# A change to a kernel

A Trainium2 kernel in raw Bass. Each change is traced through the code before it is run; then its result is given, and at the end why.

## The inputs

From the reference program:

~~~python
kernel_name = 'mk_adj_ffn_d1_adj_r2_6c1e4a'
~~~

The reference program's inputs, by name, type and shape:

~~~text
x: float32 [2048, 512]
adj: float32 [2048, 2048]
L0_gnn_W_seq: float32 [512, 512]
L0_gnn_a1: float32 [32]
L0_gnn_a2: float32 [32]
L0_gnn_W_out: float32 [512, 512]
L0_gnn_b_out: float32 [512]
L0_ffn_g1: float32 [512]
L0_ffn_w_qkv: float32 [512, 1536]
L0_ffn_w_o: float32 [512, 512]
L0_ffn_g2: float32 [512]
L0_ffn_w_router: float32 [512, 8]
L0_ffn_w1: float32 [8, 512, 1024]
L0_ffn_w2: float32 [8, 1024, 512]
~~~

## The kernel

This version passes the check below. Parts that the changes do not touch are left out, as marked.

~~~python
from contextlib import ExitStack
import concourse.bass as bass
import numpy as np
from concourse import mybir
F32 = mybir.dt.float32
F32R = mybir.dt.float32r
BF16 = mybir.dt.bfloat16
I32 = mybir.dt.int32
U32 = mybir.dt.uint32
ALU = mybir.AluOpType
ACT = mybir.ActivationFunctionType
AX = mybir.AxisListType.X
ds = bass.ds
P = 128
N, D = 2048, 512
T = N // P
KD = D // P
H, DH = 16, 32
LN_EPS, RMS_EPS = 1e-5, 1e-6
ALPHA = 0.2
BANK = 512
# ... lines 22 to 29 left out
    def sb(self, name, shape, dt=F32):
        return self.ctx.enter_context(self.nc.sbuf_tensor(f"{self.name}_{name}", shape, dt))
# ... lines 32 to 35 left out
        self.eng, self.sem, self.n = eng, sem, 0
# ... lines 37 to 43 left out
def stage_sequence(nc, sem, keep, x, adj, w_seq, a1, a2):
    seq, adjT, s1, s2 = keep["seq"], keep["adjT"], keep["s1"], keep["s2"]
    with Stage(nc, "a") as st:
        X = keep["V"]
        xT = st.sb("xT", [P, KD, N])
# ... lines 49 to 58 left out
        ps_t = [st.ps(f"t{i}", [P, BANK]) for i in range(2)]
        ps_s = [st.ps(f"s{i}", [P, BANK]) for i in range(2)]
# ... lines 61 to 71 left out
        ident, ident_b = keep["ident"], keep["ident_b"]
        consts = keep["consts_ready"]
        with nc.Block() as block:
# ... lines 75 to 153 left out
            def _(pe):
# ... lines 155 to 164 left out
                def turn(t):
                    r = t % 2
                    pe.wait_ge(adj_ready[r], t // 2 + 1)
                    if t >= 2:
                        pe.wait_ge(stored[r], t // 2)
                    for j in range(T):
                        mm = pe.transpose(ps_a[r][:, j * P:(j + 1) * P], adj_b[r][:, j * P:(j + 1) * P], ident_b[:, :])
                    mm.then_inc(turned[r], 1)
# ... lines 173 to 192 left out
def stage_factors(nc, sem, keep, uac_dram):
    s1, s2, ident = keep["s1"], keep["s2"], keep["ident"]
    fB, fD, bias, Dp = (keep[n] for n in ("B", "D", "bias", "Dp"))
    with Stage(nc, "f") as st:
# ... lines 197 to 204 left out
        rows = st.sb("rows", [P, 6, P])
# ... lines 206 to 271 left out
def stage_masks(nc, sem, keep, uac_dram, near_dram):
# ... lines 273 to 275 left out
    with Stage(nc, "m") as st:
# ... lines 277 to 280 left out
        R = work[:, :].rearrange("p (t c) -> p t c", t=T)
        U, V = st.sb("U", [P, BANK]), work[:, 0:BANK]
        S = [st.sb(f"S{i}", [P, T, SPLITS, C], BF16) for i in range(2)]
# ... lines 284 to 295 left out
        setup, link = sem("m_setup"), sem("m_link")
# ... lines 297 to 308 left out
        with nc.Block() as block:
# ... lines 310 to 326 left out
            def _(sp):
                def row(n, h):
# ... lines 329 to 381 left out
            def _(dve):
# ... lines 383 to 432 left out
                def near_scale(c):
# ... lines 434 to 436 left out
                    cut = slice(c * BANK, (c + 1) * BANK)
# ... lines 438 to 469 left out
            def _(pe):
# ... lines 471 to 489 left out
                for h in range(H):
# ... lines 491 to 497 left out
                    for j in range(T):
                        n = h * T + j
                        first, last = j == 0, j == T - 1
# ... lines 501 to 521 left out
def stage_gnn_output(nc, sem, keep, x, w_out, b_out, g1, xe_dram):
    hT, X1, xgT, mv, rstd, ident = (keep[n] for n in ("hT", "X1", "xgT", "mv", "rstd", "ident"))
    with Stage(nc, "o") as st:
# ... lines 525 to 534 left out
        ps_t = [st.ps(f"t{i}", [P, BANK]) for i in range(2)]
        ps_s = [st.ps(f"s{i}", [P, BANK]) for i in range(2)]
# ... lines 537 to 539 left out
        ve_ready, sd_ready, y_ready, ms_ready, xg_ready, t_full, t_ready = (
# ... lines 541 to 633 left out
EXPERTS, FFN, TOP, CAP = 8, 1024, 2, 640
ROWS = 3 * DH
NC = N // BANK
def stage_qkv(nc, sem, keep, w_qkv, cos, sin, parts_dram):
    xgT, V = keep["xgT"], keep["V"]
    with Stage(nc, "q") as st:
        W = st.sb("w", [P, KD, 3 * D])
        C, S = st.sb("cos", [P, N]), st.sb("sin", [P, N])
        raw = [st.sb(f"raw{i}", [P, BANK]) for i in range(2)]
        swap = [st.sb(f"swap{i}", [P, BANK]) for i in range(2)]
        turn = [st.sb(f"turn{i}", [P, BANK]) for i in range(2)]
# ... lines 645 to 651 left out
        sent = [sem(f"q_sent{i}") for i in range(2)]
        jobs = [(m, g, c) for m in range(2) for g in range(KD) for c in range(NC)]
        with nc.Block() as block:
            @block.sync
            def _(sp):
# ... lines 657 to 661 left out
                for n, (m, g, c) in enumerate(jobs):
                    sp.wait_ge(parts_ready, n + 1)
                    for z, part in enumerate((hi, lo)):
                        sp.dma_start(parts_dram[2 * m + z, g * P:(g + 1) * P, c * BANK:(c + 1) * BANK],
                                     part[n % 2][:, :].bitcast(F32)).then_inc(sent[n % 2], 16)
                for r in range(2):
                    sp.wait_ge(sent[r], 32 * len(jobs) // 2)
# ... lines 669 to 691 left out
            def _(act):
                for t in range(T):
                    act.wait_ge(full, t + 1)
                    act.activation(V[:, t, :], ps[t % 4][:, :], ACT.Copy).then_inc(v_done, 1)
                for n in range(len(jobs)):
# ... lines 697 to 700 left out
                    act.activation(raw[n % 2][:, :], ps[n % 4][:, :], ACT.Copy).then_inc(raw_ready, 1)
# ... lines 702 to 711 left out
            def _(dve):
                lk = Link(dve, link)
                dve.wait_ge(t_in, 32)
                for n, (m, g, c) in enumerate(jobs):
# ... lines 716 to 721 left out
                    if n >= 2:
                        dve.wait_ge(sent[r], 32 * (n // 2))
                    lk(dve.tensor_copy(hi[r][:, :], swap[r][:, :]))
                    dve.tensor_tensor(lo[r][:, :], swap[r][:, :], hi[r][:, :].bitcast(F32), ALU.subtract).then_inc(parts_ready, 1)
def stage_attention(nc, sem, keep, parts_dram, o_dram):
    V, ident, ident_b = keep["V"], keep["ident"], keep["ident_b"]
    SCALE = float(DH) ** -0.5
    BIG = -1e30
    QUADS, G = H // 4, 4
    STEPS = [(c, kt, max(0, kt - 4 * c) * P) for c in range(NC) for kt in range(4 * c + 4)]
    NS = len(STEPS)
    BEGIN = {c: min(s for s in range(NS) if STEPS[s][0] == c) for c in range(NC)}
    END = {c: max(s for s in range(NS) if STEPS[s][0] == c) for c in range(NC)}
# ... lines 735 to 741 stand in the diff
            mine.insert(LATE, ("turn", c - 1))
        ENTRIES += mine
    ENTRIES.append(("turn", NC - 1))
    NE = len(ENTRIES)
    LAST_OF = {c: max(i for i, (kind, p) in enumerate(ENTRIES) if kind == "piece" and p[1] // 4 == c) for c in range(NC)}
    FIRST_OF = {c: min(i for i, (kind, p) in enumerate(ENTRIES) if kind == "piece" and p[1] // 4 == c) for c in range(NC)}
    HALF = NS // 2
    def even(s, s0, s1, n0, n1):
        return n0 + (n1 - n0) * (s + 1 - s0) // (s1 - s0)
    AHEAD = 16 + 1 + 32 + 1 + 32
# ... lines 752 to 758 stand in the diff
        return even(min(s, HALF), 0, HALF + 1, AHEAD, NE)
    def next_until(q, s):
# ... lines 761 to 775 stand in the diff
        triq, trik = st.sb("triq", [P, P], BF16), st.sb("trik", [P, P], BF16)
        rm = st.sb("rm", [P, G, T, NC])
        m = st.sb("m", [P, G, 4])
        mT = st.sb("mT", [4 * G, P], F32R)
        out = [st.sb(f"out{i}", [P, BANK]) for i in range(2)]
        den = [st.sb(f"den{i}", [P, BANK]) for i in range(2)]
        ps_s = st.ps("s", [P, G, BANK])
        ps_o, ps_d = st.ps("o", [P, BANK]), st.ps("d", [P, BANK])
# ... lines 784 to 789 stand in the diff
        exp_done = [sem(f"t_exp{z}") for z in range(2)]
        summed = [sem(f"t_summed{z}") for z in range(2)]
        pv_done, den_done, o_copied, d_copied, entry_full, entry_read, m_ready, mT_ready, setup, link = (
            sem("t_" + n) for n in ("pv", "dend", "o_copied", "d_copied", "ef", "er", "m_ready", "mTr", "setup", "link"))
        o_sent = [sem(f"t_o_sent{i}") for i in range(2)]
        d_sent = [sem(f"t_d_sent{i}") for i in range(2)]
# ... lines 796 to 826 stand in the diff
                    cut = slice(c * BANK, (c + 1) * BANK)
                    sp.wait_ge(o_copied, u + 1)
                    for h in range(G):
                        row = (q * G + h) * OUT
                        sp.dma_start(o_dram[row:row + DH, cut], out[u % 2][h * DH:(h + 1) * DH, :]).then_inc(o_sent[u % 2], 16)
                    sp.wait_ge(d_copied, u + 1)
# ... lines 833 to 844 stand in the diff
                        load_q(q + 1, 0)
                    store(q, 0)
                    maxima(q, 2)
                    if more:
                        load_q(q + 1, 1)
                    store(q, 1)
                    maxima(q, 3)
                    if more:
                        load_q(q + 1, 2)
                    store(q, 2)
                    if more:
                        maxima(q + 1, 0)
                        maxima(q + 1, 1)
                        load_q(q + 1, 3)
                    if q + 2 < QUADS:
                        load_k(q + 2)
                    store(q, 3)
                for i in range(2):
                    sp.wait_ge(o_sent[i], 64 * QUADS * NC // 2)
                    sp.wait_ge(d_sent[i], 64 * QUADS * NC // 2)
            @block.gpsimd
            def _(pool):
# ... lines 867 to 877 stand in the diff
                    if k >= 1:
                        pool.wait_ge(den_done, k)
                    for z in range(2):
                        pool.wait_ge(exp_done[z], a + 2)
                        two = slice(2 * z, 2 * z + 2)
                        if wide < off:
                            pool.tensor_copy(total[:, two, wide:off], E[a % 3][:, two, wide:off]).then_inc(summed[z], 1)
                        pool.tensor_tensor(total[:, two, off:BANK], E[a % 3][:, two, off:BANK],
                                           E[(a + 1) % 3][:, two, off:BANK], ALU.add).then_inc(summed[z], 1)
            def denominators_out(act, u):
                q, c = divmod(u, NC)
                act.wait_ge(den_done, (q * NS + END[c] + 1) // 2)
                if u >= 2:
                    act.wait_ge(d_sent[u % 2], 64 * (u // 2))
                act.activation(den[u % 2][:, :], ps_d[:, :], ACT.Copy).then_inc(d_copied, 1)
            @block.scalar
            def _(act):
                for n in range(QUADS * NS):
                    q, s = divmod(n, NS)
                    c, kt, off = STEPS[s]
                    for z in range(2):
# ... lines 899 to 902 left out
                        two = slice(2 * z, 2 * z + 2)
                        act.activation(E[n % 3][:, two, off:BANK], ps_s[:, two, off:BANK], ACT.Exp,
                                       scale=SCALE).then_inc(exp_done[z], 1)
                    if n >= 3 and (n - 3) % NS in END.values():
                        u = (n - 3) // NS * NC + STEPS[(n - 3) % NS][0]
                        denominators_out(act, u)
                denominators_out(act, QUADS * NC - 1)
# ... lines 910 to 918 stand in the diff
                    dve.wait_ge(pv_done, q * NS + END[c] + 1)
# ... lines 920 to 925 stand in the diff
                    if kind == "turn":
                        c = what
                        u = q * NC + c
                        if u >= 1:
                            dve.wait_ge(m_in[(u - 1) % NC], 64 * ((u - 1) // NC + 1))
                        lk(dve.tensor_copy(mT[:, :], ps_m[i % 2][0:4 * G, 0:P]))
                        dve.sem_inc(mT_ready, 1)
                        dve.sem_inc(entry_read, 1)
                        return
                    h, t, ch, w = what
                    dve.tensor_reduce(rm[:, h, t, ch:ch + 1], ps_m[i % 2][:, 0:w], AX, ALU.max).then_inc(entry_read, 1)
                    c = t // 4
                    if i == LAST_OF[c]:
                        dve.wait_ge(entry_read, q * NE + i + 1)
                        lk(dve.tensor_reduce(m[:, :, :], rm[:, :, 4 * c:4 * c + 4, 0:c + 1], AX, ALU.max))
                        lk(dve.tensor_scalar(m[:, :, :], m[:, :, :], -1.0, None, ALU.mult))
                        dve.sem_inc(m_ready, 1)
                own, coming = START, 0
                for i in range(START):
# ... lines 945 to 965 stand in the diff
                    kind, what = ENTRIES[i]
                    n = q * NE + i
                    if kind == "turn":
                        pe.wait_ge(m_ready, q * NC + what + 1)
                        if n >= 2:
                            pe.wait_ge(entry_read, n - 1)
                        pe.transpose(ps_m[i % 2][0:4 * G, 0:P], m[:, :, :].rearrange("p h t -> p (h t)"),
                                     ident[:, :]).then_inc(entry_full, 1)
                        return
# ... lines 975 to 990 stand in the diff
                def scores(n, z):
                    q, s = divmod(n, NS)
# ... lines 993 to 1004 stand in the diff
                def values(n):
                    q, s = divmod(n, NS)
                    c, kt, off = STEPS[s]
                    if kt == 0 and n:
                        pe.wait_ge(o_copied, q * NC + c)
                    for z in range(2):
                        pe.wait_ge(exp_done[z], n + 1)
                    for h in range(G):
                        mm = pe.matmul(ps_o[h * DH:(h + 1) * DH, off:BANK], V[:, kt, (q * G + h) * DH:(q * G + h + 1) * DH],
                                       E[n % 3][:, h, off:BANK], start=(kt == 0), stop=(kt == 4 * c + 3))
                    mm.then_inc(pv_done, 1)
                def denominators(k):
                    q, s = divmod(2 * k, NS)
                    c, kt, off = STEPS[s]
                    last = kt == 4 * c + 2
                    if kt == 0 and k:
                        pe.wait_ge(d_copied, q * NC + c)
                    for z in range(2):
                        pe.wait_ge(summed[z], SUMS[k + 1])
                    for h in range(G):
# ... lines 1025 to 1031 stand in the diff
                for z in range(2):
                    scores(0, z)
                for q in range(QUADS):
# ... lines 1035 to 1050 stand in the diff
                                done += 1
                            while coming < later and done < goal:
# ... lines 1053 to 1058 stand in the diff
    X1, Z, mv, rstd, prob, ident = (keep[n] for n in ("X1", "Z", "mv", "rstd", "prob", "ident"))
    with Stage(nc, "r") as st:
        W, Wr = st.sb("w", [P, KD, D]), st.sb("wr", [P, KD, EXPERTS])
        oT = st.sb("oT", [P, KD, N])
        share = st.sb("share", [P, H * N // P])
        by = [st.sb(f"by{c}", [P, KD, BANK]) for c in range(2)]
# ... lines 1065 to 1072 left out
        ps_t = [st.ps(f"t{i}", [P, BANK]) for i in range(2)]
        ps_l = st.ps("l", [P, BANK])
        o_in = [sem(f"r_o_in{c}") for c in range(NC)]
        by_in = [sem(f"r_by_in{c}") for c in range(2)]
        den_in, share_ready, share_out, o_ready = (sem("r_" + n) for n in ("den_in", "share", "share_out", "o_ready"))
        w_in, link, full, y_ready, ms_ready, ve_ready, sd_ready, z_ready, zT_full, zT_ready = (
            sem("r_" + n) for n in ("w_in", "link", "full", "y", "ms", "ve", "sd", "z", "zTf", "zTr"))
        lg_full, res_ready, res_out, shifted, exp_done = (sem("r_" + n) for n in ("lg", "res", "res_out", "shift", "exp"))
        with nc.Block() as block:
            @block.sync
            def _(sp):
                ov = o_dram.rearrange("(h d) n -> h d n", d=DH + 1)
                sp.dma_start(share[:, :], ov[:, DH, :].rearrange("h (b q) -> h b q", b=P // H)).then_inc(den_in, 16)
                ok = ov.rearrange("(k g) d n -> g d k n", k=KD)
                for c in range(NC):
                    for g in range(P // DH):
                        sp.dma_start(oT[g * DH:(g + 1) * DH, :, c * BANK:(c + 1) * BANK],
                                     ok[g, 0:DH, :, c * BANK:(c + 1) * BANK]).then_inc(o_in[c], 16)
# ... lines 1091 to 1099 left out
            def _(pool):
# ... lines 1101 to 1104 left out
                for c in range(NC):
                    if c >= 2:
                        pool.wait_ge(o_ready, c - 1)
                    for g in range(P // DH):
                        pool.dma_start(by[c % 2][g * DH:(g + 1) * DH, :, :],
                                       rv[g, :, c * BANK:(c + 1) * BANK].partition_broadcast(DH)).then_inc(by_in[c % 2], 16)
                for t in range(T):
                    pool.wait_ge(y_ready, t + 1)
                    pool.tensor_tensor(X1[:, t, :], X1[:, t, :], Z[:, t, :], ALU.add).then_inc(res_ready, 1)
            @block.tensor
            def _(pe):
                pe.wait_ge(w_in, 48)
                for t in range(T):
                    if t % 4 == 0:
                        pe.wait_ge(o_ready, t // 4 + 1)
                    if t >= 4:
                        pe.wait_ge(y_ready, t - 3)
# ... lines 1122 to 1142 left out
            def _(act):
                for t in range(T):
                    act.wait_ge(y_ready, t + 1)
# ... lines 1146 to 1150 left out
                for t in range(T):
# ... lines 1152 to 1154 left out
                    act.activation(zT[t % 2][:, :, :], ps_t[t % 2][:, :].rearrange("p (k q) -> p k q", q=P),
                                   ACT.Copy).then_inc(zT_ready, 1)
# ... lines 1157 to 1159 left out
            def _(dve):
# ... lines 1161 to 1163 left out
                for t in range(T):
                    if t % 4 == 0:
# ... lines 1166 to 1168 left out
                        part = oT[:, :, c * BANK:(c + 1) * BANK]
# ... lines 1170 to 1194 left out
def stage_slots(nc, sem, keep, xe_dram):
    Z, prob, gate, place = (keep[n] for n in ("Z", "prob", "gate", "place"))
    E = EXPERTS
    with Stage(nc, "s") as st:
# ... lines 1199 to 1201 left out
        rank, G, sel, over, tie, tmp, slot = (st.sb(n, [P, T, E]) for n in ("rank", "G", "sel", "over", "tie", "tmp", "slot"))
# ... lines 1203 to 1206 left out
        first = st.sb("first", [P, E])
        onesb, before = st.sb("onesb", [P, P], BF16), st.sb("before", [P, P], BF16)
# ... lines 1209 to 1214 left out
        setup, link, hit_ready, counted, kept_ready, placed, index_ready, scattered = (
# ... lines 1216 to 1218 left out
        with nc.Block() as block:
            @block.gpsimd
            def _(pool):
# ... lines 1222 to 1227 left out
                pool.affine_select(out=lower[:, :, :], in_=lower[:, :, :], compare_op=ALU.is_gt, fill=0.0,
                                   base=0, pattern=[[1, E], [-1, E]], channel_multiplier=0).then_inc(setup, 1)
                pool.affine_select(out=before[:, :], in_=before[:, :], compare_op=ALU.is_gt, fill=0.0,
                                   base=0, pattern=[[1, P]], channel_multiplier=-1).then_inc(setup, 1)
# ... lines 1232 to 1239 left out
            def _(dve):
                lk = Link(dve, link)
                dve.wait_ge(setup, 5 + E)
# ... lines 1243 to 1296 left out
            def _(pe):
                pe.wait_ge(setup, 5 + E)
# ... lines 1299 to 1310 left out
ST = CAP // P
HC = CAP // 2
def stage_experts(nc, sem, keep, w1, w2, xe_dram, ye_dram):
    ident = keep["ident"]
    with Stage(nc, "e") as st:
# ... lines 1316 to 1318 left out
        xe = st.sb("xe", [P, ST, D])
        xT = [st.sb(f"xT{n}", [P, KD, CAP], F32R) for n in ("h", "l")]
        hT = [st.sb(f"hT{n}", [P, FK, CAP], F32R) for n in ("h", "l")]
        ye = [st.sb(f"ye{i}", [P, D]) for i in range(2)]
        ps_h = [st.ps(f"h{i}", [P, BANK]) for i in range(4)]
        ps_t = [st.ps(f"t{i}", [P, BANK]) for i in range(2)]
        ps_y = [st.ps(f"y{i}", [P, BANK]) for i in range(2)]
        w1_in, w2_in, xe_in = sem("e_w1_in"), sem("e_w2_in"), sem("e_xe_in")
        w1_high, w1_ready, w2_high, w2_ready = (sem("e_" + n) for n in ("w1h", "w1r", "w2h", "w2r"))
        w1_used, w2_used = sem("e_w1_used"), sem("e_w2_used")
        x_full, x_high, x_ready = sem("e_xf"), sem("e_xh"), sem("e_xr")
        h_full, h_high, h_ready = sem("e_hf"), sem("e_hh"), sem("e_hr")
        y_full, y_ready = sem("e_yf"), sem("e_yr")
# ... lines 1332 to 1337 stand in the diff
            @block.sync
            def _(sp):
                def load(e, first=False):
                    if not first:
                        sp.wait_ge(w1_ready, e * 4)
                    sp.dma_start(w1r[:, :, :], w1[ds(e, 1), :, :].rearrange("e (k p) f -> p (e k) f", p=P)).then_inc(w1_in, 16)
                    if not first:
                        sp.wait_ge(x_full, e * ST)
                    sp.dma_start(xe[:, :, :], xe_dram[ds(e * CAP, CAP), :].rearrange("(s p) d -> p s d", p=P)).then_inc(xe_in, 16)
                    if not first:
# ... lines 1348 to 1358 stand in the diff
                        pool.wait_ge(y_sent[s % 2], e * (16 * (3 if s % 2 == 0 else 2)) + 16 * (s // 2 + 1))
            def split_plan(eng, which, e, n, high):
                raw, parts, cut, arrived, used, hs, rs = (
                    (w1r, w1s, w1c, w1_in, w1_used, w1_high, w1_ready) if which == 1 else
                    (w2r, w2s, w2c, w2_in, w2_used, w2_high, w2_ready))
                if high:
                    if n == 0:
                        eng.wait_ge(arrived, e * 16 + 16)
                        eng.wait_ge(used, e + 1)
                    eng.activation(cut(parts[0], n), cut(raw, n), ACT.Copy).then_inc(hs, 1)
                else:
                    eng.wait_ge(hs, e * 4 + n + 1)
                    eng.tensor_tensor(cut(parts[1], n), cut(raw, n), cut(parts[0], n).bitcast(F32),
# ... lines 1372 to 1384 stand in the diff
                            split_plan(act, 2, e, n // 4, True)
# ... lines 1386 to 1407 stand in the diff
                            split_plan(dve, 2, e, n // 4, False)
                        dve.wait_ge(h_high, e * HN + n + 1)
                        f, half = n // 2, n % 2
# ... lines 1411 to 1449 stand in the diff
                            pe.wait_ge(x_ready, e * ST + ST)
# ... lines 1451 to 1457 stand in the diff
                            for wp, xp in PARTS:
                                mm = pe.matmul(ps_h[n % 4][:, 0:HC], w1s[wp][:, k, f * P:(f + 1) * P],
                                               xT[xp][:, k, half * HC:(half + 1) * HC],
                                               start=(m == 0), stop=(m == 3 * KD - 1))
                                m += 1
# ... lines 1463 to 1475 stand in the diff
                            for wp, hp in PARTS:
                                mm = pe.matmul(ps_y[s % 2][:, :], hT[hp][:, f, s * P:(s + 1) * P], w2s[wp][:, f, :],
# ... lines 1478 to 1495 stand in the diff
    with Stage(nc, "c") as st:
        base = st.sb("base", [P, T, D])
        part = [[st.sb(f"part{i}{c}", [P, D]) for c in range(TOP)] for i in range(R)]
        base_in = [sem(f"c_base_in{i}") for i in range(4)]
        got = [sem(f"c_got{i}") for i in range(R)]
        link, used, done, sent = (sem("c_" + n) for n in ("link", "used", "done", "sent"))
        rv = res_dram.rearrange("(t p) d -> p t d", p=P)
        ov = out.rearrange("(t p) d -> p t d", p=P)
        with nc.Block() as block:
            @block.sync
            def _(sp):
                for c in range(4):
                    sp.dma_start(base[:, 4 * c:4 * c + 4, :], rv[:, 4 * c:4 * c + 4, :]).then_inc(base_in[c], 16)
                for t in range(0, T, 2):
                    sp.wait_ge(done, t + 2)
                    sp.dma_start(ov[:, t:t + 2, :], base[:, t:t + 2, :]).then_inc(sent, 16)
                sp.wait_ge(sent, 16 * T // 2)
            @block.gpsimd
            def _(pool):
                for t in range(T):
                    if t >= R:
                        pool.wait_ge(used, t - R + 1)
                    for c in range(TOP):
                        pool.indirect_dma_start(out=part[t % R][c][:, :], out_offset=None, in_=ye_dram,
                                                in_offset=bass.IndirectOffsetOnAxis(ap=place[:, c, t:t + 1], axis=0),
                                                bounds_check=EXPERTS * CAP - 1, oob_is_err=False).then_inc(got[t % R], 16)
            @block.vector
            def _(dve):
                lk = Link(dve, link)
                for t in range(T):
# ... lines 1526 to 1532 left out
                    dve.sem_inc(done, 1)
# ... lines 1534 to 1540 left out
def program(nc, ins, outs, scratch, upto=99):
    sems = {}
    ctx = ExitStack()
    with ctx:
        def sem(name):
            if name not in sems:
                sems[name] = nc.alloc_semaphore(name=name)
            return sems[name]
        def recycle():
            nc.clear_and_free_semaphores(list(sems.values()))
# ... lines 1551 to 1553 left out
        with Stage(nc, "all") as whole:
            keep["ident"], keep["ident_b"] = whole.sb("ident", [P, P]), whole.sb("ident_b", [P, P], BF16)
            keep["prob"] = whole.sb("prob", [P, T, EXPERTS])
            keep["gate"], keep["place"] = whole.sb("gate", [P, TOP, T]), whole.sb("place", [P, TOP, T], U32)
            with Stage(nc, "k") as k:
                rows = k.sb("rows", [P, T * D])
# ... lines 1560 to 1585 left out
                stage_slots(nc, sem, keep, scratch["xe"])
            stage_experts(nc, sem, keep, ins["L0_ffn_w1"], ins["L0_ffn_w2"], scratch["xe"], scratch["ye"])
            stage_combine(nc, sem, keep, scratch["res"], scratch["ye"], outs[0])
# ... lines 1589 to 1605 left out
~~~

## The check

Each version is built for the chip and then run in the instruction-level simulator with its race detector on. The run must end, and the outputs must be finite and agree with the reference within bounds. A version can fail by a data race, a semaphore race, a deadlock, NaN or inf, wrong values, a read of memory that it has not written, or a refusal by the build. The simulator fills memory that was never written with NaN and refuses most reads of bytes that still belong to an earlier tile.

## Change 1, to the kernel above

~~~diff
--- before.py
+++ after.py
@@ -735,7 +735,7 @@
     def pieces(c):
         return [(h, t, ch, BANK if ch < t // 4 else (t % 4 + 1) * P)
                 for h in range(G) for t in range(4 * c, 4 * c + 4) for ch in range(c + 1)]
-    ENTRIES, LATE = [], 4
+    ENTRIES, LATE = [], 3
     for c in range(NC):
         mine = [("piece", p) for p in pieces(c)]
         if c:
@@ -752,7 +752,7 @@
     def own_until(q, s):
         if q == 0:
             if s < 2:
-                return even(s, 0, 2, 33, 49)
+                return even(s, 0, 2, START, 49)
             if s < 9:
                 return even(s, 2, 9, 49, 98)
             return even(min(s, HALF), 9, HALF + 1, 98, NE)
@@ -761,15 +761,15 @@
         if q == QUADS - 1 or s <= HALF:
             return 0
         return even(s, HALF + 1, NS, 0, AHEAD)
-    START = 33
+    START = 28
     SUMS = [0]
     for k in range(QUADS * NS // 2):
         SUMS.append(SUMS[k] + (2 if STEPS[2 * k % NS][2] < STEPS[(2 * k + 1) % NS][2] else 1))
     K1 = ROWS + 1
     OUT = DH + 1
     with Stage(nc, "t") as st:
-        Q = [st.sb(f"Q{h}", [P, N], F32R) for h in range(G)]
-        K = [[st.sb(f"K{r}{h}", [P, N], F32R) for h in range(G)] for r in range(2)]
+        Q = st.sb("Q", [P, G, N], F32R)
+        K = [st.sb(f"K{r}", [P, G, N], F32R) for r in range(2)]
         E = [st.sb(f"E{i}", [P, G, BANK]) for i in range(3)]
         total = st.sb("total", [P, G, BANK])
         ones = st.sb("ones", [P, DH])
@@ -784,6 +784,7 @@
         ps_m = [st.ps(f"m{i}", [P, BANK]) for i in range(2)]
         k_first = [sem(f"t_k_first{c}") for c in range(NC)]
         k_in = [sem(f"t_k_in{r}") for r in range(2)]
+        k_ones = [sem(f"t_k_ones{r}") for r in range(2)]
         q_in = [sem(f"t_q_in{c}") for c in range(NC)]
         m_in = [sem(f"t_m_in{c}") for c in range(NC)]
         s_full = [sem(f"t_s_full{z}") for z in range(2)]
@@ -796,31 +797,27 @@
         with nc.Block() as block:
             @block.sync
             def _(sp):
-                def rows(q, h, order):
-                    row = (q * G + h) * DH
-                    return [(b, parts_dram[part, row:row + DH, :]) for b, part in enumerate(order)]
+                def rows(q, part, cut=slice(0, N)):
+                    return parts_dram[part, q * G * DH:(q + 1) * G * DH, cut].rearrange("(g d) n -> d g n", g=G)
                 def load_k(q):
                     if q >= 2:
                         sp.wait_ge(s_full[1], (q - 1) * NS)
-                    for h in range(G):
-                        for b, src in rows(q, h, (2, 3, 2)):
-                            sp.dma_start(K[q % 2][h][b * DH:(b + 1) * DH, :].bitcast(F32), src).then_inc(k_in[q % 2], 16)
+                    for b, part in enumerate((2, 3, 2)):
+                        sp.dma_start(K[q % 2][b * DH:(b + 1) * DH, :, :].bitcast(F32), rows(q, part)).then_inc(k_in[q % 2], 16)
                 def load_k_first(c):
                     cut = slice(c * BANK, (c + 1) * BANK)
-                    for h in range(G):
-                        for b, src in rows(0, h, (2, 3, 2)):
-                            sp.dma_start(K[0][h][b * DH:(b + 1) * DH, cut].bitcast(F32), src[:, cut]).then_inc(k_first[c], 16)
+                    for b, part in enumerate((2, 3, 2)):
+                        sp.dma_start(K[0][b * DH:(b + 1) * DH, :, cut].bitcast(F32), rows(0, part, cut)).then_inc(k_first[c], 16)
                 def load_q(q, c):
                     if q >= 1:
                         sp.wait_ge(s_full[1], (q - 1) * NS + END[c] + 1)
                     cut = slice(c * BANK, (c + 1) * BANK)
-                    for h in range(G):
-                        for b, src in rows(q, h, (0, 0, 1)):
-                            sp.dma_start(Q[h][b * DH:(b + 1) * DH, cut].bitcast(F32), src[:, cut]).then_inc(q_in[c], 16)
+                    for b, part in enumerate((0, 0, 1)):
+                        sp.dma_start(Q[b * DH:(b + 1) * DH, :, cut].bitcast(F32), rows(q, part, cut)).then_inc(q_in[c], 16)
                 def maxima(q, c):
                     sp.wait_ge(mT_ready, q * NC + c + 1)
                     for h in range(G):
-                        sp.dma_start(Q[h][ROWS:K1, c * BANK:(c + 1) * BANK].bitcast(F32).rearrange("p (t q) -> p t q", t=4),
+                        sp.dma_start(Q[ROWS:K1, h, c * BANK:(c + 1) * BANK].bitcast(F32).rearrange("p (t q) -> p t q", t=4),
                                      mT[4 * h:4 * h + 4, :].bitcast(F32)).then_inc(m_in[c], 16)
                 def store(q, c):
                     u = q * NC + c
@@ -833,12 +830,15 @@
                     for h in range(G):
                         row = (q * G + h) * OUT + DH
                         sp.dma_start(o_dram[row:row + 1, cut], den[u % 2][h * DH:h * DH + 1, :]).then_inc(d_sent[u % 2], 16)
-                for c in range(NC):
+                for c in range(2):
                     load_q(0, c)
                     load_k_first(c)
                 maxima(0, 0)
+                for c in range(2, NC):
+                    load_q(0, c)
+                    load_k_first(c)
+                maxima(0, 1)
                 load_k(1)
-                maxima(0, 1)
                 for q in range(QUADS):
                     more = q + 1 < QUADS
                     if more:
@@ -867,11 +867,15 @@
                 pool.memset(triq[:, :], 0.0).then_inc(setup, 1)
                 pool.memset(trik[:, :], 0.0).then_inc(setup, 1)
                 pool.memset(ones[:, :], 1.0).then_inc(setup, 1)
-                pool.wait_ge(setup, 3 + 2 * G)
+                pool.wait_ge(setup, 3)
                 pool.affine_select(out=triq[:, :], in_=triq[:, :], compare_op=ALU.is_ge, fill=BIG,
                                    base=0, pattern=[[-1, P]], channel_multiplier=1).then_inc(setup, 1)
                 pool.affine_select(out=trik[:, :], in_=trik[:, :], compare_op=ALU.is_ge, fill=BIG,
                                    base=0, pattern=[[1, P]], channel_multiplier=-1).then_inc(setup, 1)
+                pool.wait_ge(setup, 5)
+                for r in range(2):
+                    pool.memset(K[r][ROWS:K1, :, :].bitcast(F32), 1.0).then_inc(k_ones[r], 1)
+                    pool.wait_ge(k_ones[r], 1)
                 for k in range(QUADS * NS // 2):
                     a = 2 * k
                     wide, off = STEPS[a % NS][2], STEPS[(a + 1) % NS][2]
@@ -910,9 +914,6 @@
             @block.vector
             def _(dve):
                 lk = Link(dve, link)
-                for r in range(2):
-                    for h in range(G):
-                        dve.memset(K[r][h][ROWS:K1, :].bitcast(F32), 1.0).then_inc(setup, 1)
                 lk(dve.memset(rm[:, :, :, :], -3e38))
                 def copy(q, c):
                     u = q * NC + c
@@ -920,6 +921,11 @@
                     if u >= 2:
                         dve.wait_ge(o_sent[u % 2], 64 * (u // 2))
                     dve.tensor_copy(out[u % 2][:, :], ps_o[:, :]).then_inc(o_copied, 1)
+                def copy_behind(q, s):
+                    if s - 1 in END.values():
+                        copy(q, STEPS[s - 1][0])
+                    elif s == 0 and q:
+                        copy(q - 1, NC - 1)
                 def entry(q, i):
                     kind, what = ENTRIES[i]
                     dve.wait_ge(entry_full, q * NE + i + 1)
@@ -945,21 +951,18 @@
                     entry(0, i)
                 for q in range(QUADS):
                     for s in range(NS):
-                        upto, later = own_until(q, s), next_until(q, s)
-                        first = (upto - own + later - coming + 1) // 2
-                        done = 0
-                        for g in range(2):
-                            while own < upto and (g == 1 or done < first):
-                                entry(q, own)
-                                own += 1
-                                done += 1
-                            while coming < later and (g == 1 or done < first):
-                                entry(q + 1, coming)
-                                coming += 1
-                                done += 1
-                            if g == 0 and s in END.values():
-                                copy(q, STEPS[s][0])
+                        for i in range(own, own_until(q, s)):
+                            if i == own + 1:
+                                copy_behind(q, s)
+                            entry(q, i)
+                        if own_until(q, s) <= own + 1:
+                            copy_behind(q, s)
+                        own = own_until(q, s)
+                        for i in range(coming, next_until(q, s)):
+                            entry(q + 1, i)
+                        coming = next_until(q, s)
                     own, coming = coming, 0
+                copy(QUADS - 1, NC - 1)
             @block.tensor
             def _(pe):
                 def entry(q, i):
@@ -975,16 +978,16 @@
                     h, t, ch, w = what
                     c = t // 4
                     if i == FIRST_OF[c]:
-                        pe.wait_ge(q_in[c], 192 * (q + 1))
+                        pe.wait_ge(q_in[c], 48 * (q + 1))
                         if q == 0:
-                            pe.wait_ge(k_first[c], 192)
+                            pe.wait_ge(k_first[c], 48)
                         elif c == 0:
-                            pe.wait_ge(k_in[q % 2], 192 * ((q + 1) // 2))
+                            pe.wait_ge(k_in[q % 2], 48 * ((q + 1) // 2))
                     if n >= 2:
                         pe.wait_ge(entry_read, n - 1)
                     diag = ch == c
-                    mm = pe.matmul(ps_m[i % 2][:, 0:w], Q[h][0:ROWS, t * P:(t + 1) * P],
-                                   K[q % 2][h][0:ROWS, ch * BANK:ch * BANK + w], start=True, stop=not diag)
+                    mm = pe.matmul(ps_m[i % 2][:, 0:w], Q[0:ROWS, h, t * P:(t + 1) * P],
+                                   K[q % 2][0:ROWS, h, ch * BANK:ch * BANK + w], start=True, stop=not diag)
                     if diag:
                         mm = pe.matmul(ps_m[i % 2][:, w - P:w], ident_b[:, :], triq[:, :], start=False, stop=True)
                     mm.then_inc(entry_full, 1)
@@ -993,12 +996,14 @@
                     c, kt, off = STEPS[s]
                     if s == BEGIN[c] and z == 0:
                         pe.wait_ge(m_in[c], 64 * (q + 1))
+                        if c == 0 and q < 2:
+                            pe.wait_ge(k_ones[q], 1)
                     if n >= 1:
                         pe.wait_ge(exp_done[z], n)
                     diag = kt >= 4 * c
                     for h in (2 * z, 2 * z + 1):
-                        mm = pe.matmul(ps_s[:, h, off:BANK], K[q % 2][h][0:K1, kt * P:(kt + 1) * P],
-                                       Q[h][0:K1, c * BANK + off:(c + 1) * BANK], start=True, stop=not diag)
+                        mm = pe.matmul(ps_s[:, h, off:BANK], K[q % 2][0:K1, h, kt * P:(kt + 1) * P],
+                                       Q[0:K1, h, c * BANK + off:(c + 1) * BANK], start=True, stop=not diag)
                         if diag:
                             mm = pe.matmul(ps_s[:, h, off:off + P], ident_b[:, :], trik[:, :], start=False, stop=True)
                     mm.then_inc(s_full[z], 1)
@@ -1025,7 +1030,7 @@
                         mm = pe.matmul(ps_d[h * DH:(h + 1) * DH, off:BANK], ones[:, :], total[:, h, off:BANK],
                                        start=(kt == 0), stop=last)
                     mm.then_inc(den_done, 1)
-                pe.wait_ge(setup, 5 + 2 * G)
+                pe.wait_ge(setup, 5)
                 own, coming = START, 0
                 for i in range(START):
                     entry(0, i)
@@ -1035,16 +1040,10 @@
                     for s in range(NS):
                         n = q * NS + s
                         upto, later = own_until(q, s), next_until(q, s)
-                        first = (upto - own + later - coming + 1) // 2
                         done = 0
-                        for g in range(4):
-                            if g < 2 and n + 1 < QUADS * NS:
-                                scores(n + 1, g)
-                            if g == 2:
-                                if n >= 2 and n % 2 == 0:
-                                    denominators(n // 2 - 1)
-                                values(n)
-                            goal = (first // 2, first, first, upto - own + later - coming + done)[g]
+                        whole = upto - own + later - coming
+                        for g in range(3):
+                            goal = ((whole + 3) // 4, (whole + 1) // 2, whole)[g]
                             while own < upto and done < goal:
                                 entry(q, own)
                                 own += 1
@@ -1053,6 +1052,11 @@
                                 entry(q + 1, coming)
                                 coming += 1
                                 done += 1
+                            if g < 2 and n + 1 < QUADS * NS:
+                                scores(n + 1, g)
+                        if n >= 2 and n % 2 == 0:
+                            denominators(n // 2 - 1)
+                        values(n)
                     own, coming = coming, 0
                 denominators(QUADS * NS // 2 - 1)
 def stage_router(nc, sem, keep, w_o, g2, w_router, o_dram, rec_dram, res_dram):
@@ -1332,6 +1336,7 @@
         y_sent = [sem(f"e_ys{i}") for i in range(2)]
         PARTS = ((0, 0), (0, 1), (1, 0))
         HN = 2 * FK
+        BEHIND = {0: (0, 1), 1: (2,), 2: (3,), 3: (4,), 4: ()}
         w1c = lambda a, n: a[:, n, :]
         w2c = lambda a, n: a[:, 2 * n:2 * n + 2, :]
         with nc.Block() as block:
@@ -1348,11 +1353,11 @@
                         sp.wait_ge(w2_ready, e * 4)
                     sp.dma_start(w2r[:, :, :], w2[ds(e, 1), :, :].rearrange("e (f p) d -> p (e f) d", p=P)).then_inc(w2_in, 16)
                 load(0, first=True)
-                with sp.Fori(1, EXPERTS) as e:
+                for e in range(1, EXPERTS):
                     load(e)
             @block.gpsimd
             def _(pool):
-                with pool.Fori(0, EXPERTS) as e:
+                for e in range(EXPERTS):
                     for s in range(ST):
                         pool.wait_ge(y_ready, e * ST + s + 1)
                         pool.dma_start(ye_dram[ds(e * CAP + s * P, P), :], ye[s % 2][:, :]).then_inc(y_sent[s % 2], 16)
@@ -1372,13 +1377,15 @@
                                       ALU.subtract).then_inc(rs, 1)
             @block.scalar
             def _(act):
+                def tokens(e, s):
+                    act.wait_ge(x_full, e * ST + s + 1)
+                    act.activation(xT[0][:, :, s * P:(s + 1) * P],
+                                   ps_t[s % 2][:, :].rearrange("p (k q) -> p k q", q=P), ACT.Copy).then_inc(x_high, 1)
                 def inputs(e):
-                    for n in range(4):
-                        split_plan(act, 1, e, n, True)
                     for s in range(ST):
-                        act.wait_ge(x_full, e * ST + s + 1)
-                        act.activation(xT[0][:, :, s * P:(s + 1) * P],
-                                       ps_t[s % 2][:, :].rearrange("p (k q) -> p k q", q=P), ACT.Copy).then_inc(x_high, 1)
+                        if s < 4:
+                            split_plan(act, 1, e, s, True)
+                        tokens(e, s)
                 def hidden(e):
                     for n in range(HN):
                         if n % 4 == 0:
@@ -1386,22 +1393,17 @@
                         act.wait_ge(h_full, e * HN + n + 1)
                         f, half = n // 2, n % 2
                         act.activation(hT[0][:, f, half * HC:(half + 1) * HC], ps_h[n % 4][:, 0:HC], ACT.Relu).then_inc(h_high, 1)
-                inputs(0)
-                with act.Fori(0, EXPERTS - 1) as e:
+                for e in range(EXPERTS):
+                    inputs(e)
                     hidden(e)
-                    inputs(e + 1)
-                hidden(EXPERTS - 1)
             @block.vector
             def _(dve):
-                def inputs(e):
-                    for n in range(4):
-                        split_plan(dve, 1, e, n, False)
-                    for s in range(ST):
-                        dve.wait_ge(x_high, e * ST + s + 1)
-                        cut = xT[0][:, :, s * P:(s + 1) * P]
-                        dve.tensor_tensor(xT[1][:, :, s * P:(s + 1) * P],
-                                          ps_t[s % 2][:, :].rearrange("p (k q) -> p k q", q=P), cut.bitcast(F32),
-                                          ALU.subtract).then_inc(x_ready, 1)
+                def tokens(e, s):
+                    dve.wait_ge(x_high, e * ST + s + 1)
+                    cut = xT[0][:, :, s * P:(s + 1) * P]
+                    dve.tensor_tensor(xT[1][:, :, s * P:(s + 1) * P],
+                                      ps_t[s % 2][:, :].rearrange("p (k q) -> p k q", q=P), cut.bitcast(F32),
+                                      ALU.subtract).then_inc(x_ready, 1)
                 def hidden(e):
                     for n in range(HN):
                         if n % 4 == 0:
@@ -1411,39 +1413,38 @@
                         cut = slice(half * HC, (half + 1) * HC)
                         dve.scalar_tensor_tensor(hT[1][:, f, cut], ps_h[n % 4][:, 0:HC], 0.0,
                                                  hT[0][:, f, cut].bitcast(F32), ALU.max, ALU.subtract).then_inc(h_ready, 1)
-                def outputs(e, first=False):
+                def output(e, s):
+                    dve.wait_ge(y_full, e * ST + s + 1)
+                    sent = e * (16 * (3 if s % 2 == 0 else 2)) + 16 * (s // 2)
+                    if sent:
+                        dve.wait_ge(y_sent[s % 2], sent)
+                    dve.tensor_copy(ye[s % 2][:, :], ps_y[s % 2][:, :]).then_inc(y_ready, 1)
+                for s in range(ST):
+                    if s < 4:
+                        split_plan(dve, 1, 0, s, False)
+                    tokens(0, s)
+                for e in range(EXPERTS):
+                    hidden(e)
                     for s in range(ST):
-                        dve.wait_ge(y_full, e * ST + s + 1)
-                        if s >= 2:
-                            dve.wait_ge(y_sent[s % 2], e * (16 * (3 if s % 2 == 0 else 2)) + 16 * (s // 2))
-                        elif not first:
-                            dve.wait_ge(y_sent[s % 2], e * (16 * (3 if s % 2 == 0 else 2)))
-                        dve.tensor_copy(ye[s % 2][:, :], ps_y[s % 2][:, :]).then_inc(y_ready, 1)
-                inputs(0)
-                hidden(0)
-                inputs(1)
-                outputs(0, first=True)
-                with dve.Fori(1, EXPERTS - 1) as e:
-                    hidden(e)
-                    inputs(e + 1)
-                    outputs(e)
-                hidden(EXPERTS - 1)
-                outputs(EXPERTS - 1)
+                        if e + 1 < EXPERTS and s < 4:
+                            split_plan(dve, 1, e + 1, s, False)
+                        output(e, s)
+                        if e + 1 < EXPERTS:
+                            for n in BEHIND[s]:
+                                tokens(e + 1, n)
             @block.tensor
             def _(pe):
                 pe.sem_inc(w1_used, 1)
                 pe.sem_inc(w2_used, 1)
-                def turn(e, first=False):
-                    pe.wait_ge(xe_in, e * 16 + 16)
-                    for s in range(ST):
-                        if s >= 2:
-                            pe.wait_ge(x_ready, e * ST + s - 1)
-                        elif not first:
-                            pe.wait_ge(x_ready, e * ST)
-                        for k in range(KD):
-                            mm = pe.transpose(ps_t[s % 2][:, k * P:(k + 1) * P], xe[:, s, k * P:(k + 1) * P], ident[:, :])
-                        mm.then_inc(x_full, 1)
-                def hidden(e, first=False):
+                def turn(e, s):
+                    if s == 0:
+                        pe.wait_ge(xe_in, e * 16 + 16)
+                    if e * ST + s >= 2:
+                        pe.wait_ge(x_ready, e * ST + s - 1 if s >= 2 else e * ST)
+                    for k in range(KD):
+                        mm = pe.transpose(ps_t[s % 2][:, k * P:(k + 1) * P], xe[:, s, k * P:(k + 1) * P], ident[:, :])
+                    mm.then_inc(x_full, 1)
+                def hidden(e):
                     for n in range(HN):
                         f, half = n // 2, n % 2
                         if n == 0:
@@ -1451,7 +1452,7 @@
                             pe.wait_ge(w1_ready, e * 4 + 4)
                         if n >= 4:
                             pe.wait_ge(h_ready, e * HN + n - 3)
-                        elif not first:
+                        elif e:
                             pe.wait_ge(h_ready, e * HN)
                         m = 0
                         for k in range(KD):
@@ -1463,13 +1464,13 @@
                         mm.then_inc(h_full, 1)
                     pe.wait_ge(h_full, e * HN + HN)
                     pe.sem_inc(w1_used, 1)
-                def outputs(e, first=False):
+                def outputs(e):
                     pe.wait_ge(h_ready, e * HN + HN)
                     pe.wait_ge(w2_ready, e * 4 + 4)
                     for s in range(ST):
                         if s >= 2:
                             pe.wait_ge(y_ready, e * ST + s - 1)
-                        elif not first:
+                        elif e:
                             pe.wait_ge(y_ready, e * ST)
                         m = 0
                         for f in range(FK):
@@ -1478,18 +1479,16 @@
                                                start=(m == 0), stop=(m == 3 * FK - 1))
                                 m += 1
                         mm.then_inc(y_full, 1)
+                        if e + 1 < EXPERTS:
+                            for n in BEHIND[s]:
+                                turn(e + 1, n)
                     pe.wait_ge(y_full, e * ST + ST)
                     pe.sem_inc(w2_used, 1)
-                turn(0, first=True)
-                hidden(0, first=True)
-                turn(1)
-                outputs(0, first=True)
-                with pe.Fori(1, EXPERTS - 1) as e:
+                for s in range(ST):
+                    turn(0, s)
+                for e in range(EXPERTS):
                     hidden(e)
-                    turn(e + 1)
                     outputs(e)
-                hidden(EXPERTS - 1)
-                outputs(EXPERTS - 1)
 def stage_combine(nc, sem, keep, res_dram, ye_dram, out):
     gate, place = keep["gate"], keep["place"]
     R = 4
~~~

### Trace

1. Hunks in order.
 - `LATE` goes 4→3 and `START` 33→28, with `own_until` following `START`.
 - Q and each K become one `[P, G, N]` tile instead of G tiles.
 - `k_ones[0..1]` are new semaphores.
 - `rows` and the loads become three DMAs covering all heads, so thresholds go 192→48.
 - Sync's first loads and maxima are reordered.
 - The ones row (partition 96) of K moves from vector to gpsimd, and `setup` goes 5+2G→5.
 - The vector copy of `ps_o` moves into the next step (`copy_behind`).
 - The tensor engine issues entries before scores.
 - In the experts stage the `Fori` loops are unrolled, and turns and tokens of expert e+1 are interleaved with outputs of e (`BEHIND`).

2. Entry numbering. Pieces per c are 16, 32, 48, 64. Turns now sit at 16+3=19, 49+3=52, 98+3=101 and 163, so NE=164. This is even, so `ps_m[i % 2]` keeps parity across q. Chunk boundaries stay 16, 49, 98, 163, and AHEAD=82 still lies inside c=2. Does `START=28` still contain turn 0? Yes: 19 < 28.

3. Startup on sync. `load_q/load_k_first` for c=0,1 come first, then `maxima(0, 0)` waits `mT_ready` 1. Entries 0..19 touch only c=0 and c=1, both already issued. `maxima(0, 1)` needs turn 52, preceded by c=2 pieces 49..51; `range(2, NC)` loads those before it. No circle here.

4. Turns against scores, q=0. NS=40, END = 3, 11, 23, 39. `own_until`: s=0→38, 1→49, 2→56, 8→98, 9→103, 20→164. Turn 1 falls in s=2, and scores(4) is issued in iteration 3. Turn 2 falls in s=9, and scores(12) in iteration 11. Turn 3 falls in s=20, and scores(24) in iteration 23. `maxima(0, 2)` sits behind `store(0, 0)`, which needs the copy at s=4 and scalar's `denominators_out` at n=6, so it is ahead of need. `maxima(0, 3)` follows `store(0, 1)` (scalar n=14). All turns precede the scores that need them.

5. Rollover to q=1. `next_until` runs from s=21 as 82*(s-20)//19: turn 0 at s=25, turn 1 at s=33. `maxima(1, 0)` follows `store(0, 2)`, which needs the copy at s=24 and scalar n=26; scores(40) is issued in iteration 39. Vector's turn 1 wait on `m_in[0]` ≥128 is met by that maxima. For q=1, s=4 reaches entry 98 (c=3), needing `load_q(1, 3)`, which waits `s_full[1]` ≥40; that is long met. Turn 2 falls in s=5 and scores(52) follows at iteration 51.

6. Does `copy_behind` starve the tensor engine? At s=4 vector reads entry 63, then copies, waiting `pv_done` ≥4 from values(3) in iteration 3. Tensor reaches `pe.wait_ge(o_copied, q * NC + c)` only in values(4), after all entries of iteration 4, and vector can serve those: the copy does not depend on them. At s=24 there are no own entries, so `own_until(q, s) <= own + 1` copies first. At q=1, s=0, own runs 82..84 and the copy of u=3 falls at 83. The last one is `copy(QUADS - 1, NC - 1)`. That makes 16 copies for 16 stores. `out` reuse: u=5 at q=1, s=12 waits for `store(0, 3)`, whose `d_copied` 4 comes at scalar n=42, before n=52.

7. Entry order on the two engines must match. Own entries end at s=20 and coming entries start at s=21, so they never mix, and both engines walk 0..163 in turn. The goals (whole+3)//4, (whole+1)//2, whole issue every entry by g=2. scores(n+1) remains before denominators and values(n), as before.

8. Load counts. Three DMAs × 16 = 48 for `q_in`, `k_first`, `k_in`. For q=1, `k_in[1]` ≥48; q=2, `k_in[0]` ≥48; q=3, `k_in[1]` ≥96. These match load_k(1), (2), (3). Source shape: 128 rows rearranged "(g d) n -> d g n" is [32, 4, n]; the destination is [32, 4, n] on partitions 32b. Partition is dim 0 and the last dim is contiguous, as the Trainium skill's SBUF page demands. WAR: `load_q(q+1, c)` waits `s_full[1]` at END[c]+1, and piece matmuls on the same cut precede those scores. The wait is on z=1, issued after z=0 on tensor, whose matmuls complete in program order per the TensorE page.

9. Who writes partition 96 of K before scores read `[0:K1]`? Gpsimd memsets `K[r][ROWS:K1]` and raises `k_ones[r]`; tensor waits `k_ones[q]` at c=0, z=0 for q=0 and 1, covering z=1 and later steps. DMAs write only 0..95, so the ones persist for q=2,3. Start partition 96 is a quadrant start in SBUF, and gpsimd may write there.

10. `setup` loses vector's eight increments. Gpsimd's three memsets give 3 and the two selects give 5; `pool.wait_ge(setup, 3)` and tensor's 5 match, with no other printed incrementer. Maxima still fill row 96 of Q per head: 4×16=64, agreeing with `m_in`.

11. Space: one tile of G*N*4 = 32768 bytes replaces four of 8192. SBUF use is unchanged.

12. Experts, sequence. Tensor after hidden(e): y0, turns 0,1 of e+1, y1, turn 2, y2, turn 3, y3, turn 4, y4. Vector: split0, out0, tok0, tok1, split1, out1, tok2, split2, out2, tok3, split3, out3, tok4, out4. Scalar: split0, tok0, split1, tok1, …, tok4, then hidden. For e=0: turn(1,2) waits `x_ready` ≥6, raised by vector tok0, which needs turn 0 and scalar tok0, and stands behind split0 and out0. y2 waits `y_ready` ≥1, from out0. turn(1,4) waits ≥8, tok2. y4 waits ≥3, out2. Vector's split1 needs scalar split1, behind scalar tok0, which needs turn 0 after y0. Every edge points backwards.

13. Do the early tokens overwrite `xT` under hidden(e)? Turns follow hidden(e) on tensor, which ends with `pe.wait_ge(h_full, e * HN + HN)`; scalar waits `x_full`, vector waits `x_high`. `ps_t`: turn(1,0) and turn(1,1) wait `x_ready` ≥5, the whole of expert 0, including bank 0's s=4.

14. Weights. Scalar's split of w1 for e+1 waits `w1_used` e+2, raised after hidden(e); vector follows `hs`. Sync's loads wait `w1_ready` e*4, `x_full` e*ST, `w2_ready` e*4, all of expert e-1. `xe` for e+1 is awaited by turn's `xe_in`.

15. Output buffer: e=0, s=0 and 1 skip the wait; s=2 waits 16 on `y_sent[0]`; e=1 waits 48 (s=0) and 32 (s=1); e=7, s=4 waits 336+32=368. Gpsimd's completions give 3 and 2 sends per expert, so these agree. `ds(e, 1)` with a Python integer was already exercised by `load(0, first=True)`.

16. Weighing. The riskiest new access is tensor's read of K's row 96, closed by `pe.wait_ge(k_ones[q], 1)`; next is the tensor–vector interleave in experts, whose waits all lead back to earlier work. The scalar lines 899–902 are left out, but their neighbours' relative order did not change. No fault was found, so the forecast is that the version passes.

Verdict before the run: it passes the check (chance of passing: 91 in 100).

### Result

The version passed the check. It also gave the right result on a Trainium2 chip.

## Why change 1 passed

A near version failed with a data race:

~~~text
RaceCondition: Serialization hazard (Pool instruction with Q7 core 6 writing SBUF partitions 96-111 then Pool instruction with Q7 core 0 writing SBUF partitions 96-111): the earlier instruction is Pool instruction #68 and engine Pool is only synchronized with Pool instructions through #66 when the current instruction issues; two Q7 cores both reading, or both writing, the same 16 SBUF partitions at the same time can corrupt data and hang the Pool engine (seen on trn2 hardware). Make the Pool engine wait for the earlier instruction's completion before it issues the current one.
Earlier instruction:
[cut]
~~~

From that version to this one (the hunks that bear on the fault; 2 others are left out):

~~~diff
--- before.py
+++ after.py
@@ -873,6 +873,8 @@
                 pool.affine_select(out=trik[:, :], in_=trik[:, :], compare_op=ALU.is_ge, fill=BIG,
                                    base=0, pattern=[[1, P]], channel_multiplier=-1).then_inc(setup, 1)
+                pool.wait_ge(setup, 5)
                 for r in range(2):
                     pool.memset(K[r][ROWS:K1, :, :].bitcast(F32), 1.0).then_inc(k_ones[r], 1)
+                    pool.wait_ge(k_ones[r], 1)
                 for k in range(QUADS * NS // 2):
                     a = 2 * k
~~~

The fragile place is the ones row of K, moved to the Pool engine: `pool.memset(K[r][ROWS:K1, :, :].bitcast(F32), 1.0)` starts at partition 96. Q7 cores count from the operand's start partition, so core 0 writes 96-111's group there, while the `triq`/`trik` selects, starting at 0, give 96-111 to core 6. The Trainium skill's GPSIMD page says consecutive Pool instructions are no barrier between cores; the message states the deciding rule, that two cores writing the same 16 partitions need a completion wait between them.

The near version lacked that wait. Its message names core 6 then core 0 on 96-111, with Pool synchronized only through #66 while #68 is the earlier one: likely the `trik` select, then the first K memset. `pool.wait_ge(setup, 5)` requires all three memsets and both selects complete, closing that pair.

`pool.wait_ge(k_ones[r], 1)` guards the opposite crossing, core 0's memset followed by `total` work at start 0. For r = 0 the `exp_done` wait also leads back to `k_ones[0]` through the scores; for r = 1 scores wait on `k_ones[1]` only at q = 1, so Pool's own wait is needed. A version lacking only that wait is not shown. The vector changes do not touch this pair.

The trace in hindsight. The trace reached the pass without meeting the main risk. Step 9 asks only who writes partition 96 and ends at "gpsimd may write there"; step 10 matches the counts 3 and 5 but does not see that `pool.wait_ge(setup, 5)` separates core 6 from core 0. Step 16 therefore rests the riskiest access on tensor's wait, which does not order Pool against Pool. Step 8 credits the SBUF page with asking for a contiguous last dim, which is a rule of the DMA page. Step 2 (NE = 164, turns 19, 52, 101, 163), steps 4 to 6 and steps 12 to 15 (thresholds 6, 8, 368) recount correctly and carry the no-deadlock part. Step 16 leaned on left-out scalar lines. The run settles the interleaving and counts for the simulator; the chip run gave the right result too.

To carry over. When a Pool memset or other operand starts at a partition other than its neighbours' start, map each instruction's Q7 cores from its own start partition and check for a Pool wait on the earlier one's completion wherever different cores meet on the same 16 partitions.
